# A change to a kernel

A Trainium2 kernel in raw Bass. Each change is traced through the code before it is run; then its result is given, and at the end why.

## The inputs

From the reference program:

~~~python
kernel_name = 'mk_flamingo_gated_d1_seqx_r8_3b777a'
~~~

The reference program's inputs, by name, type and shape:

~~~text
x: float32 [4, 256, 128]
ctx_2048: float32 [4, 256, 256]
mask_BxS2_fk1: float32 [4, 256]
g_xattn: float32 [1]
g_ffn: float32 [1]
L0_xattn_W_src: float32 [256, 256]
L0_xattn_b_src: float32 [256]
L0_xattn_W_tgt: float32 [128, 128]
L0_xattn_b_tgt: float32 [128]
L0_xattn_W_out: float32 [128, 256]
L0_xattn_b_out: float32 [128]
L0_ffn_router_w: float32 [128, 8]
L0_ffn_router_b: float32 [8]
L0_ffn_w1: float32 [8, 128, 1024]
L0_ffn_b1: float32 [8, 1024]
L0_ffn_w2: float32 [8, 512, 128]
L0_ffn_b2: float32 [8, 128]
~~~

## The kernel

This version passes the check below. Parts that the changes do not touch are left out, as marked.

~~~python
import concourse.bass as bass
from concourse import mybir
from contextlib import ExitStack
B, S, D, F = 4, 256, 128, 256
H, HD = 8, 16
HP = 32
G, HG = 2, 4
P = 128
N = B * S
NT = N // P
E, HID = 8, 512
ROUTED = NT + E - 1
HC = HID // P
PAY = D + 1
EPS = 1e-5
MASKED = -2.0 ** 100
NOWHERE = 4 * N
A_ID, A_WK, A_BQK, A_MASK, A_GATES, A_END = 0, 128, 640, 644, 652, 654
B_WQ, B_RW, B_RB, B_TRI, B_THR, B_PRI, B_ROW, B_TILE, B_TROW = 0, 256, 264, 272, 400, 464, 472, 488, 608
B_END = 623
WARM_UP, FFN_WARM_UP = 58, 56
VPAD_SET, QBD_SET, FILL_SET, ALL_SET = 5, 6, 8, 12
C_WV, C_WOX, C_WOA, C_BV, C_BO, C_END = 0, 256, 384, 512, 640, 768
assert B_TROW + ROUTED == B_END
def build(nc, x, ctxT, mask_row, key_mask, query_mask, pack_a, pack_b, pack_c, w1, b1, w2, b2, out):
    f32, f32r, bf16, i32 = mybir.dt.float32, mybir.dt.float32r, mybir.dt.bfloat16, mybir.dt.int32
    ALU, ACT, AX = mybir.AluOpType, mybir.ActivationFunctionType, mybir.AxisListType
    ds = bass.ds
    slots = nc.dram_tensor("slots", (E * N + P, PAY), f32).ap()
    x1_dram = nc.dram_tensor("x1_dram", (N, D), f32).ap()
    with ExitStack() as ctx:
        def sb(name, shape, dt=f32):
            return ctx.enter_context(nc.sbuf_tensor(name, shape, dt))
        def sem(name):
            return ctx.enter_context(nc.semaphore(name))
        a_sb = sb("a_sb", [P, A_END])
        ident = a_sb[:, A_ID:A_ID + P]
        b_sb = sb("b_sb", [P, B_END])
        wq_sb = b_sb[:, B_WQ:B_WQ + G * P]
        rw_sb, rb_sb = b_sb[:, B_RW:B_RW + E], b_sb[:, B_RB:B_RB + E]
        c_sb = sb("c_sb", [P, C_END])
        wv_sb = c_sb[:, C_WV:C_WV + 2 * D].rearrange("p (f d) -> p f d", f=2)
        wox_sb, woa_sb = c_sb[:, C_WOX:C_WOX + D], c_sb[:, C_WOA:C_WOA + D]
        bv_sb, bo_sb = c_sb[:, C_BV:C_BV + D], c_sb[:, C_BO:C_BO + D]
        maskcol_sb = sb("maskcol_sb", [P, NT])
        tg = sb("tg", [P, 2])
        warm = sb("warm", [1, 2])
        w1_sb = sb("w1_sb", [P, E * 2 * HID])
        w2_sb = sb("w2_sb", [P, E * HC * D])
        b2_sb = sb("b2_sb", [P, E * D])
        tri_bf = sb("tri_bf", [P, P], bf16)
        ones_bf = sb("ones_bf", [P, P], bf16)
        ones_f = sb("ones_f", [P, E])
        stats = sb("stats", [P, NT, 6])
        mv = sb("mv", [P, NT, 2])
        veps = sb("veps", [P, NT])
        rstd = sb("rstd", [P, NT])
        stats2 = sb("stats2", [P, NT, 6])
        mv2 = sb("mv2", [P, NT, 2])
        veps2 = sb("veps2", [P, NT])
        rstd2 = sb("rstd2", [P, NT])
        half_neg = sb("half_neg", [P, NT])
        xnT = sb("xnT", [P, N])
        k1 = sb("k1", [P, G, N])
        q1 = sb("q1", [P, G, N])
        k1r = sb("k1r", [P, G, N], f32r)
        q1r = sb("q1r", [P, G, N], f32r)
        vpad = sb("vpad", [P, NT, H, HP])
        negmax = sb("negmax", [P, 2, G, 2, P])
        q2 = sb("q2", [P, 2, G, S])
        x1 = sb("x1", [P, NT, D])
        qbd = sb("qbd", [P, 2, G, HG, S])
        probs = sb("probs", [P, G, 2, HG, S])
        o_sb = sb("o_sb", [P, G * S])
        rec = sb("rec", [P, 4, HG])
        attn = sb("attn", [P, 2, G, HG * HD])
        attnT = sb("attnT", [P, S])
        bot = sb("bot", [P, D])
        pay = sb("pay", [P, NT, PAY])
        xn2T = sb("xn2T", [P, S])
        xb = sb("xb", [P, NT, D])
        early = sb("early", [P, E * 2 * HID])
        b1_sb = early
        taken = [0]
        def carve(*shape):
            n = 1
            for d in shape:
                n *= d
            v = early[:, taken[0]:taken[0] + n]
            taken[0] += n
            return v.rearrange("p (a b) -> p a b", a=shape[0]) if len(shape) == 2 else v
        ctx_sb, maskkq, xn, x_sb = carve(2, N), carve(2, N), carve(NT, D), carve(NT, D)
        bmv = carve(NT, D)
        wk_sb = a_sb[:, A_WK:A_WK + 2 * G * P].rearrange("p (f o) -> p f o", f=2)
        bqk_sb = a_sb[:, A_BQK:A_BQK + 2 * G].rearrange("p (s g) -> p s g", s=2)
        assert taken[0] <= E * 2 * HID
        mask4, masked4 = [probs[0:HG, g, 0, :, :].rearrange("p j t -> p (j t)") for g in range(2)]
        gsb, asb = k1[:, 0, :].rearrange("p (a b) -> p a b", a=2), k1[:, 1, :].rearrange("p (a b) -> p a b", a=2)
        sg, u = q1[:, 0, :].rearrange("p (a b) -> p a b", a=2), q1[:, 1, :].rearrange("p (a b) -> p a b", a=2)
        gT = xb[:, :, :].rearrange("p t d -> p (t d)").rearrange("p (a b) -> p a b", a=2)
# ... lines 101 to 106 left out
        before = sb("before", [P, NT + 1, E], bf16)
# ... lines 108 to 110 left out
        posf = sb("posf", [P, 2])
        base_bf = sb("base_bf", [1, 2, E], bf16)
        placed = sb("placed", [P, 2, E])
        pos = sb("pos", [P, NT], i32)
        past = sb("past", [P, ROUTED, E])
        npast = sb("npast", [P, ROUTED])
        expert = sb("expert", [P, ROUTED], i32)
        skip = sb("skip", [P, E])
        skipped = sb("skipped", [P, ROUTED, E])
        rowsum = sb("rowsum", [P, ROUTED])
        rowplus = sb("rowplus", [P, ROUTED])
        first_row = sb("first_row", [P, ROUTED], i32)
        fill = sb("fill", [P, PAY])
        xs = sb("xs", [P, 2, PAY])
        ids = sb("ids", [P, ROUTED], i32)
        x1g = sb("x1g", [P, 2, D])
        xT = sb("xT", [P, 2, P])
        yb = sb("yb", [P, 2, D])
        res = sb("res", [P, 2, D])
        bank = [ctx.enter_context(nc.psum_tensor(f"bank{i}", [P, 512], f32)) for i in range(8)]
        x_in, mask_in, a_in, b_in, c_in = map(sem, "x_in mask_in a_in b_in c_in".split())
        w1_in, w2_in, b1_in = map(sem, "w1_in w2_in b1_in".split())
        pool_set, chain, bot_rdy, achain = map(sem, "pool_set dve_step bot_rdy act_step".split())
        masked_rdy, var_rdy, rstd_rdy, xn_rdy = map(sem, "masked_rdy var_rdy rstd_rdy xn_rdy".split())
        ctx_in, kmask_in, qmask_in, masked_in = [[sem(f"{name}{half}") for half in range(2)] for name in
                                                 "ctx_in kmask_in qmask_in masked_in".split()]
        xnT_ps, xnT_rdy, kq_ps, kq_rdy, kqr_rdy, v_ps, v_rdy, bmv_rdy, tg_rdy, xb_rdy = map(
            sem, "xnT_ps xnT_rdy kq_ps kq_rdy kqr_rdy v_ps v_rdy bmv_rdy tg_rdy xb_rdy".split())
        s1_ps, max_rdy, mt_ps, q2_rdy, qbd_rdy, s2_ps, exp_rdy, av_ps, o_rdy = map(
            sem, "s1_ps max_rdy mt_ps q2_rdy qbd_rdy s2_ps exp_rdy av_ps o_rdy".split())
        sum_ps, attn_rdy, proj_ps, var2_rdy, rstd2_rdy, xn2_rdy, xn2T_ps, xn2T_rdy, lg_ps, lg_rdy, hot_rdy = map(
            sem, "sum_ps attn_rdy proj_ps var2_rdy rstd2_rdy xn2_rdy xn2T_ps xn2T_rdy lg_ps lg_rdy hot_rdy".split())
        rank_ps, pos_rdy, expert_rdy, row_rdy, filled, id_rdy, sent, b2t_rdy, x1_rdy, x1_out, maskcol_rdy, col_rdy = map(
            sem, "rank_ps pos_rdy expert_rdy row_rdy filled id_rdy sent b2t_rdy x1_rdy x1_out maskcol_rdy col_rdy".split())
        oT_ps, norm_rdy, aT_ps = map(sem, "oT_ps norm_rdy aT_ps".split())
        ids_rdy, yb_rdy, x1g_clear = map(sem, "ids_rdy yb_rdy x1g_clear".split())
        x1g_in = [sem("x1g_in0"), sem("x1g_in1")]
        xs_in = [sem("xs_in0"), sem("xs_in1")]
        out_done = [sem("out_done0"), sem("out_done1")]
        xT_ps, xT_rdy, hg_ps, ha_ps, g_rdy, a_rdy, sg_rdy, u_rdy, gT_ps, gT_rdy, y_ps, fin_rdy = map(
            sem, "xT_ps xT_rdy hg_ps ha_ps g_rdy a_rdy sg_rdy u_rdy gT_ps gT_rdy y_ps fin_rdy".split())
        block = ctx.enter_context(nc.Block())
        STEPS = range(-2, ROUTED + 1)
        def is_tile(i):
            return 0 <= i < ROUTED
        def columns(half):
            return slice(half * 512, half * 512 + 512)
        @block.sync
        def _(sp):
            def load_context(half):
                sp.dma_start(ctx_sb[:, :, columns(half)],
                             ctxT.rearrange("(f p) t -> p f t", p=P)[:, :, columns(half)]).then_inc(ctx_in[half], 16)
            sp.dma_start(x_sb, x.rearrange("(t p) d -> p t d", p=P)).then_inc(x_in, 16)
            sp.dma_start(maskkq[:, 0, columns(0)], key_mask[:, columns(0)]).then_inc(kmask_in[0], 16)
            load_context(0)
            sp.wait_ge(kmask_in[0], 16)
            sp.dma_start(b_sb[:, :], pack_b).then_inc(b_in, 16)
            sp.dma_start(maskkq[:, 1, columns(0)], query_mask[:, columns(0)]).then_inc(qmask_in[0], 16)
# ... lines 169 to 173 left out
            sp.wait_ge(masked_rdy, 1)
            sp.dma_start(maskkq[HD + 1::HP, 0, columns(1)], masked4[:, columns(1)]).then_inc(masked_in[1], 16)
            sp.dma_start(w1_sb[:, :].rearrange("p (e f) -> p e f", e=E), w1.rearrange("e p f -> p e f")).then_inc(w1_in, 16)
            sp.dma_start(w2_sb[:, :].rearrange("p (e c d) -> p e c d", e=E, c=HC),
# ... lines 178 to 181 left out
            sp.dma_start(b1_sb[:, :], b1.rearrange("e f -> (e f)").partition_broadcast(P)).then_inc(b1_in, 16)
            sp.dma_start(b2_sb[:, :], b2.rearrange("e f -> (e f)").partition_broadcast(P)).then_inc(b1_in, 16)
            for b in range(B):
                sp.wait_ge(x1_rdy, b + 1)
                sp.dma_start(x1_dram[b * S:(b + 1) * S, :].rearrange("(t p) d -> p t d", p=P),
                             x1[:, 2 * b:2 * b + 2, :]).then_inc(x1_out, 16)
            sp.wait_ge(row_rdy, 1)
            rows = [sp.value_load(first_row[0:1, i:i + 1], min_val=0, max_val=E * N) for i in range(2)]
            sp.wait_ge(sent, 16 * NT)
            for i in range(ROUTED):
                if i >= 2:
                    rows.append(sp.value_load(first_row[0:1, i:i + 1], min_val=0, max_val=E * N))
                    sp.wait_ge(xT_ps, i - 1)
                    sp.wait_ge(ids_rdy, i - 1)
                sp.dma_start(xs[:, i % 2, :], slots[ds(rows[i], P), :]).then_inc(xs_in[i % 2], 16)
            for par in range(2):
                sp.wait_ge(out_done[par], 16 * ((ROUTED + 1 - par) // 2))
        @block.gpsimd
        def _(pool):
            nc.gpsimd.memset(ones_bf[:, :], 1.0).then_inc(pool_set, 1)
            nc.gpsimd.memset(half_neg[:, :], -0.5).then_inc(pool_set, 1)
            nc.gpsimd.memset(negmax[:, :, :, :, :], 0.0).then_inc(pool_set, 1)
            nc.gpsimd.memset(vpad[:, :, :, HD:HD + 1], 1.0).then_inc(pool_set, 1)
            nc.gpsimd.memset(vpad[:, :, :, HD + 1:HP], 0.0).then_inc(pool_set, 1)
            pool.wait_ge(pool_set, 2)
            pool.wait_ge(var_rdy, 1)
            for t in (0, 4):
                nc.gpsimd.tensor_tensor(rstd[:, t:t + 4], veps[:, t:t + 4], half_neg[:, t:t + 4], ALU.pow).then_inc(rstd_rdy, 1)
            nc.gpsimd.memset(qbd[:, :, :, :, :], 0.0).then_inc(pool_set, 1)
            nc.gpsimd.memset(fill[:, 0:D], 0.0).then_inc(pool_set, 1)
            nc.gpsimd.iota(fill[:, D:PAY].bitcast(i32), pattern=[[0, 1]], base=NOWHERE,
                           channel_multiplier=0).then_inc(pool_set, 1)
            nc.gpsimd.iota(pay[:, :, D:PAY].bitcast(i32), pattern=[[P, NT], [0, 1]], base=0,
                           channel_multiplier=1).then_inc(id_rdy, 1)
            nc.gpsimd.memset(x1g[:, :, :], 0.0).then_inc(x1g_clear, 1)
            nc.gpsimd.memset(before[:, 0, :], 0.0).then_inc(pool_set, 1)
            nc.gpsimd.memset(ones_f[:, :], 1.0).then_inc(pool_set, 1)
            pool.wait_ge(a_in, 16)
            nc.gpsimd.tensor_copy(maskcol_sb[:, :], a_sb[:, A_MASK:A_MASK + NT]).then_inc(maskcol_rdy, 1)
            pool.wait_ge(c_in, 16)
            pool.wait_ge(maskcol_rdy, 1)
            nc.gpsimd.tensor_tensor(bmv, bv_sb.unsqueeze(1).broadcast_to([P, NT, D]),
                                    maskcol_sb[:, :].unsqueeze(2).broadcast_to([P, NT, D]), ALU.mult).then_inc(bmv_rdy, 1)
            pool.wait_ge(tg_rdy, 1)
            nc.gpsimd.tensor_scalar(bot[:, :], bo_sb, tg[:, 0:1], None, ALU.mult).then_inc(bot_rdy, 1)
            pool.wait_ge(bot_rdy, 1)
            pool.wait_ge(x_in, 16)
            nc.gpsimd.tensor_tensor(xb[:, :, :], x_sb, bot[:, :].unsqueeze(1).broadcast_to([P, NT, D]), ALU.add).then_inc(xb_rdy, 1)
            pool.wait_ge(pool_set, FILL_SET)
            pool.dma_start(slots.rearrange("(i p) d -> p i d", p=P),
                           fill[:, :].unsqueeze(1).broadcast_to([P, E * N // P + 1, PAY])).then_inc(filled, 16)
            pool.wait_ge(b_in, 16)
            nc.gpsimd.tensor_copy(tri_bf[:, :], b_sb[:, B_TRI:B_TRI + P]).then_inc(pool_set, 1)
            nc.gpsimd.tensor_copy(base_bf[:, :, :], b_sb[0:1, B_ROW:B_ROW + 2 * E].rearrange("p (t e) -> p t e", t=2)
                                  ).then_inc(pool_set, 1)
            def scatter_rows(b):
                pool.wait_ge(pos_rdy, b + 1)
                for t in range(2 * b, 2 * b + 2):
                    pool.indirect_dma_start(out=slots, out_offset=bass.IndirectOffsetOnAxis(ap=pos[:, t:t + 1], axis=0),
                                            in_=pay[:, t, :], in_offset=None).then_inc(sent, 16)
            for b in range(B):
                if b >= 2:
                    scatter_rows(b - 2)
                pool.wait_ge(var2_rdy, b + 1)
                nc.gpsimd.tensor_tensor(rstd2[:, 2 * b:2 * b + 2], veps2[:, 2 * b:2 * b + 2], half_neg[:, 0:2],
                                        ALU.pow).then_inc(rstd2_rdy, 1)
                if b == 0:
                    pool.wait_ge(b1_in, 32)
                    nc.gpsimd.tensor_scalar(b2_sb[:, :], b2_sb[:, :], tg[:, 1:2], None, ALU.mult).then_inc(b2t_rdy, 1)
                    pool.wait_ge(filled, 16)
                    pool.wait_ge(id_rdy, 1)
# ... lines 253 to 264 left out
                if is_tile(i):
                    pool.wait_ge(ids_rdy, i + 1)
                    pool.indirect_dma_start(out=x1g[:, i % 2, :], out_offset=None, in_=x1_dram,
                                            in_offset=bass.IndirectOffsetOnAxis(ap=ids[:, i:i + 1], axis=0),
                                            bounds_check=N - 1, oob_is_err=False).then_inc(x1g_in[i % 2], 16)
        @block.scalar
        def _(act):
            act.dma_start(mask4[:, :], mask_row.partition_broadcast(HG)).then_inc(mask_in, 16)
            act.wait_ge(pool_set, 1)
            nc.scalar.activation(warm[:, 0:1], ones_bf[0:1, 0:1], ACT.Exp).then_inc(achain, 1)
            act.dma_start(a_sb[:, :], pack_a).then_inc(a_in, 16)
            act.wait_ge(masked_rdy, 1)
            act.wait_ge(kmask_in[0], 16)
            act.dma_start(maskkq[HD + 1::HP, 0, columns(0)], masked4[:, columns(0)]).then_inc(masked_in[0], 16)
            def copy_xnT(half):
                act.wait_ge(xnT_ps, half + 1)
                nc.scalar.activation(xnT[:, columns(half)], bank[XNT_BANK[half]][:, :], ACT.Copy).then_inc(xnT_rdy, 1)
            def round_blocks(first, last):
                for n in range(first, last):
                    side, g, half = BLOCKS[n]
                    src, dst = ((k1, k1r), (q1, q1r))[side]
                    act.wait_ge(kq_rdy, n + 1)
                    nc.scalar.activation(dst[:, g, columns(half)], src[:, g, columns(half)], ACT.Copy).then_inc(kqr_rdy, 1)
            copy_xnT(0)
            round_blocks(0, 4)
            copy_xnT(1)
            act.wait_ge(a_in, 16)
            nc.scalar.activation(tg[:, :], a_sb[:, A_GATES:A_GATES + 2], ACT.Tanh).then_inc(tg_rdy, 1)
            act.wait_ge(pool_set, QBD_SET)
            def spread_queries(b, heads):
                act.wait_ge(q2_rdy, b + 1)
                if b >= 2:
                    act.wait_ge(s2_ps, 8 * (b - 1))
                for j in heads:
                    nc.scalar.activation(qbd[HP * j:HP * (j + 1), b % 2, :, j, :], q2[HP * j:HP * (j + 1), b % 2, :, :],
                                         ACT.Copy).then_inc(qbd_rdy, 1)
            def exponentials(b, g, ns):
                if b >= 1:
                    act.wait_ge(av_ps, 2 * (b - 1) + g + 1)
                for n in ns:
                    st, hf = n // 2, n % 2
                    m = 8 * b + 4 * g + n
                    act.wait_ge(s2_ps, m + 1)
                    nc.scalar.activation(probs[:, g, st, 2 * hf:2 * hf + 2, :].rearrange("p j t -> p (j t)"),
                                         bank[4 + m % 2][:, :], ACT.Exp, scale=HD ** -0.5).then_inc(exp_rdy, 1)
            spread_queries(0, range(HG))
            round_blocks(4, 7)
            for b in range(B + 2):
                if b < B:
                    exponentials(b, 0, [0, 1])
                if b >= 2:
                    act.wait_ge(xn2T_ps, b - 1)
                    nc.scalar.activation(xn2T[:, :], bank[1][:, 0:S], ACT.Copy).then_inc(xn2T_rdy, 1)
                if b < B:
                    exponentials(b, 0, [2, 3])
                if b == 0:
                    round_blocks(7, 8)
                elif b + 1 < B:
                    spread_queries(b + 1, [0, 1])
                if b < B:
                    exponentials(b, 1, [0, 1])
                if b == 0:
                    spread_queries(1, [0, 1])
                if 1 <= b <= B:
                    act.wait_ge(aT_ps, b)
                    if b >= 2:
                        act.wait_ge(proj_ps, b - 1)
                    nc.scalar.activation(attnT[:, :], bank[7][:, 0:S], ACT.Copy).then_inc(attn_rdy, 1)
                if b < B:
                    exponentials(b, 1, [2, 3])
                if b + 1 < B:
                    spread_queries(b + 1, [2, 3])
                if b < B:
                    act.wait_ge(av_ps, 2 * b + 2)
                    if b >= 1:
                        act.wait_ge(oT_ps, b)
                    nc.scalar.activation(o_sb[:, :], bank[6][:, :], ACT.Copy).then_inc(o_rdy, 1)
            nc.scalar.activation(warm[:, 1:2], ones_bf[0:1, 0:1], ACT.Sigmoid).then_inc(achain, 1)
            for s in STEPS:
                i = s + 2
                if is_tile(i):
                    act.wait_ge(xT_ps, i + 1)
                    if i >= 2:
                        act.wait_ge(ha_ps, i - 1)
                    nc.scalar.activation(xT[:, i % 2, :], bank[4][:, 0:P], ACT.Copy).then_inc(xT_rdy, 1)
                i = s + 1
                if is_tile(i):
                    act.wait_ge(g_rdy, i + 1)
                    if i >= 2:
                        act.wait_ge(u_rdy, i - 1)
                    nc.scalar.activation(sg[:, i % 2, :], gsb[:, i % 2, :], ACT.Sigmoid).then_inc(sg_rdy, 1)
                i = s
                if is_tile(i):
                    act.wait_ge(gT_ps, i + 1)
                    if i >= 2:
                        act.wait_ge(y_ps, i - 1)
                    nc.scalar.activation(gT[:, i % 2, :], bank[5][:, :], ACT.Copy).then_inc(gT_rdy, 1)
        @block.vector
        def _(dve):
            linked = [0]
            def link(ins):
                ins.then_inc(chain, 1)
                linked[0] += 1
                dve.wait_ge(chain, linked[0])
# ... lines 369 to 379 left out
            link(last)
            nc.vector.tensor_scalar(veps[:, :], mv[:, :, 1], EPS, None, ALU.add).then_inc(var_rdy, 1)
            def keys_queries(n):
                side, g, half = BLOCKS[n]
                cols = slice(half * 512, half * 512 + 512)
                dve.wait_ge(kq_ps, n + 1)
                dve.wait_ge((masked_in, qmask_in)[side][half], 16)
                nc.vector.scalar_tensor_tensor((k1, q1)[side][:, g, cols], bank[KQ_BANK[n]][:, :],
                                               bqk_sb[:, 1 - side, g:g + 1], maskkq[:, side, cols],
                                               ALU.add, ALU.mult).then_inc(kq_rdy, 1)
            def masked_values(half):
                dve.wait_ge(bmv_rdy, 1)
                dve.wait_ge(v_ps, half + 1)
                for t in range(4 * half, 4 * half + 4):
                    nc.vector.scalar_tensor_tensor(vpad[:, t, :, 0:HD],
                                                   bank[V_BANK[t // 4]][:, t % 4 * D:t % 4 * D + D].rearrange("p (h d) -> p h d", h=H),
                                                   maskcol_sb[:, t:t + 1], bmv[:, t, :].rearrange("p (h d) -> p h d", h=H),
                                                   ALU.mult, ALU.add).then_inc(v_rdy, 1)
            def maxima(b, g, heads=range(HG)):
                if b >= 2 and g == 0:
                    dve.wait_ge(mt_ps, b - 1)
                for j in heads:
                    dve.wait_ge(s1_ps, (2 * b + g) * HG + j + 1)
                    nc.vector.tensor_reduce(negmax[:, b % 2, g, :, HP * j + HD], bank[j][:, :].rearrange("p (t s) -> p t s", t=2),
                                            AX.X, ALU.max, negate=True).then_inc(max_rdy, 1)
            def shift_queries(b):
                dve.wait_ge(mt_ps, b + 1)
                if b >= 2:
                    dve.wait_ge(qbd_rdy, HG * (b - 1))
                nc.vector.tensor_tensor(q2[:, b % 2, :, :], q1[:, :, b * S:(b + 1) * S],
                                        bank[3][:, :].rearrange("p (g t) -> p g t", g=G), ALU.add).then_inc(q2_rdy, 1)
            def normalise(b):
                dve.wait_ge(oT_ps, b + 1)
                o = bank[7][:, :].rearrange("p (n j c) -> p n j c", n=4, j=HG)
                link(nc.vector.reciprocal(rec[:, :, :], o[:, :, :, HD]))
                if b >= 1:
                    dve.wait_ge(aT_ps, b)
                for g in range(G):
                    nc.vector.tensor_tensor(attn[:, :, g, :].rearrange("p t (j d) -> p t j d", j=HG),
                                            o[:, 2 * g:2 * g + 2, :, 0:HD],
                                            rec[:, 2 * g:2 * g + 2, :].unsqueeze(3).broadcast_to([P, 2, HG, HD]),
                                            ALU.mult).then_inc(norm_rdy, 1)
            def residual(b):
                dve.wait_ge(proj_ps, b + 1)
                dve.wait_ge(xb_rdy, 1)
                nc.vector.scalar_tensor_tensor(x1[:, 2 * b:2 * b + 2, :],
                                               bank[7][:, 0:2 * D].rearrange("p (t d) -> p t d", t=2), tg[:, 0:1],
                                               xb[:, 2 * b:2 * b + 2, :], ALU.mult, ALU.add).then_inc(x1_rdy, 1)
                dve.wait_ge(x1_rdy, b + 1)
                nc.vector.bn_stats(stats2[:, 2 * b, :], x1[:, 2 * b, :]).then_inc(chain, 1)
                linked[0] += 1
                link(nc.vector.bn_stats(stats2[:, 2 * b + 1, :], x1[:, 2 * b + 1, :]))
                nc.vector.bn_aggr(mv2[:, 2 * b, :], stats2[:, 2 * b, :])
                link(nc.vector.bn_aggr(mv2[:, 2 * b + 1, :], stats2[:, 2 * b + 1, :]))
                nc.vector.tensor_scalar(veps2[:, 2 * b:2 * b + 2], mv2[:, 2 * b:2 * b + 2, 1], EPS, None,
                                        ALU.add).then_inc(var2_rdy, 1)
            def second_norm(b):
                dve.wait_ge(rstd2_rdy, b + 1)
                for t in range(2 * b, 2 * b + 2):
                    nc.vector.tensor_scalar(pay[:, t, 0:D], x1[:, t, :], mv2[:, t, 0:1], rstd2[:, t:t + 1],
                                            ALU.subtract, ALU.mult).then_inc(xn2_rdy, 1)
            def route(b):
                dve.wait_ge(lg_ps, b + 1)
                nc.vector.tensor_tensor(lg[:, :, :], bank[2][:, 0:2 * E].rearrange("p (t e) -> p t e", t=2),
                                        rb_sb[:, :].unsqueeze(1).broadcast_to([P, 2, E]), ALU.add).then_inc(lg_rdy, 1)
                dve.wait_ge(lg_rdy, b + 1)
                link(nc.vector.tensor_reduce(lmax[:, :], lg[:, :, :], AX.X, ALU.max))
                link(nc.vector.tensor_tensor(hit[:, :, :], lg[:, :, :], lmax[:, :].unsqueeze(2).broadcast_to([P, 2, E]), ALU.is_equal))
                link(nc.vector.tensor_tensor(key[:, :, :], hit[:, :, :],
                                             b_sb[:, B_PRI:B_PRI + E].unsqueeze(1).broadcast_to([P, 2, E]), ALU.mult))
                link(nc.vector.tensor_reduce(kmax[:, :], key[:, :, :], AX.X, ALU.max))
                nc.vector.tensor_tensor(onehot[:, 2 * b:2 * b + 2, :], key[:, :, :],
                                        kmax[:, :].unsqueeze(2).broadcast_to([P, 2, E]), ALU.is_equal).then_inc(hot_rdy, 1)
            def places(b):
                dve.wait_ge(hot_rdy, b + 1)
                for t in range(2 * b, 2 * b + 2):
                    nc.vector.tensor_tensor(before[:, t + 1, :], before[:, t, :], onehot[:, t, :], ALU.add).then_inc(col_rdy, 1)
                    dve.wait_ge(col_rdy, t + 1)
                dve.wait_ge(rank_ps, b + 1)
                link(nc.vector.tensor_tensor(placed[:, :, :], bank[2][:, 32:32 + 2 * E].rearrange("p (t e) -> p t e", t=2), onehot[:, 2 * b:2 * b + 2, :], ALU.mult))
                link(nc.vector.tensor_reduce(posf[:, :], placed[:, :, :], AX.X, ALU.add))
                nc.vector.tensor_copy(pos[:, 2 * b:2 * b + 2], posf[:, :]).then_inc(pos_rdy, 1)
# ... lines 462 to 469 left out
            keys_queries(3)
            dve.wait_ge(pool_set, VPAD_SET)
            maxima(0, 0)
            maxima(0, 1)
# ... lines 474 to 525 left out
            def dve_expert(i):
                return dve.value_load(expert[0:1, i:i + 1], min_val=0, max_val=E - 1)
            e = [dve_expert(0)]
            for s in STEPS:
# ... lines 530 to 551 left out
                if is_tile(i):
# ... lines 553 to 559 left out
                    nc.vector.tensor_tensor(res[:, i % 2, :], yb[:, i % 2, :], x1g[:, i % 2, :],
                                            ALU.add).then_inc(fin_rdy, 1)
        @block.tensor
        def _(pe):
            def warm_up(products):
                for n in range(products):
                    nc.tensor.matmul(bank[1][:, 0:P], ones_bf[:, :], ones_bf[:, :], start=True, stop=True)
            pe.wait_ge(pool_set, 1)
            warm_up(WARM_UP)
            def project(n):
                side, g, half = BLOCKS[n]
                cols = slice(half * 512, half * 512 + 512)
                if side == 0:
                    for f in range(2):
                        mm = nc.tensor.matmul(bank[KQ_BANK[n]][:, :], wk_sb[:, f, g * P:(g + 1) * P], ctx_sb[:, f, cols],
                                              start=f == 0, stop=f == 1)
                else:
                    mm = nc.tensor.matmul(bank[KQ_BANK[n]][:, :], wq_sb[:, g * P:(g + 1) * P], xnT[:, cols], start=True, stop=True)
                mm.then_inc(kq_ps, 1)
            def transpose_xn(half):
                for t in range(4 * half, 4 * half + 4):
                    pe.wait_ge(xn_rdy, t + 1)
                    mm = nc.tensor.transpose(bank[XNT_BANK[half]][:, t % 4 * P:t % 4 * P + P], xn[:, t, :], ident)
                mm.then_inc(xnT_ps, 1)
            def project_values(half):
                pe.wait_ge(kq_rdy, (3, 8)[half])
                for t in range(4 * half, 4 * half + 4):
                    for f in range(2):
                        mm = nc.tensor.matmul(bank[V_BANK[half]][:, t % 4 * D:t % 4 * D + D], ctx_sb[:, f, t * P:(t + 1) * P],
                                              wv_sb[:, f, :], start=f == 0, stop=f == 1)
                mm.then_inc(v_ps, 1)
            pe.wait_ge(a_in, 16)
            pe.wait_ge(ctx_in[0], 16)
# ... lines 593 to 596 left out
            pe.wait_ge(xnT_rdy, 1)
            project(2)
            project(3)
            pe.wait_ge(kq_rdy, 1)
            transpose_xn(1)
            def scores_for_max(b, groups=range(G)):
                for g in groups:
                    n = 2 * b + g
                    for tt in range(2):
                        for j in range(HG):
                            if tt == 0 and n >= 1:
                                pe.wait_ge(max_rdy, (n - 1) * HG + j + 1)
                            if tt == 0 and g == 0 and j == 2 and b >= 4:
                                pe.wait_ge(pos_rdy, b - 3)
                            if tt == 0 and g == 0 and j == 3 and b >= 1:
                                pe.wait_ge(q2_rdy, b)
                            q0 = b * S + tt * P
                            mm = nc.tensor.matmul(bank[j][:, tt * S:(tt + 1) * S], q1r[HP * j:HP * (j + 1), g, q0:q0 + P],
                                                  k1r[HP * j:HP * (j + 1), g, b * S:(b + 1) * S], start=True, stop=True)
                            if tt == 1:
                                mm.then_inc(s1_ps, 1)
            def transpose_max(b):
                pe.wait_ge(max_rdy, 2 * HG * (b + 1))
                for g in range(G):
                    for tt in range(2):
                        c = (2 * g + tt) * P
                        mm = nc.tensor.transpose(bank[3][:, c:c + P], negmax[:, b % 2, g, tt, :], ident)
                mm.then_inc(mt_ps, 1)
            def scores(b, g, ns):
                pe.wait_ge(qbd_rdy, HG * (b + 1))
                for n in ns:
                    st, hf = n // 2, n % 2
                    m = 8 * b + 4 * g + n
                    if m >= 2:
                        pe.wait_ge(exp_rdy, m - 1)
                    k0 = b * S + st * P
                    nc.tensor.matmul(bank[4 + m % 2][:, :], k1[:, g, k0:k0 + P],
                                     qbd[:, b % 2, g, 2 * hf:2 * hf + 2, :].rearrange("p j t -> p (j t)"),
                                     start=True, stop=True).then_inc(s2_ps, 1)
            def values(b, g):
                if g == 0 and b >= 1:
                    pe.wait_ge(o_rdy, b)
                for st in range(2):
                    pe.wait_ge(exp_rdy, 8 * b + 4 * g + 2 * st + 2)
                    for j in range(HG):
                        mm = nc.tensor.matmul(bank[6][HP * j:HP * (j + 1), g * S:(g + 1) * S], vpad[:, 2 * b + st, HG * g + j, :],
                                              probs[:, g, st, j, :], start=st == 0, stop=st == 1)
                mm.then_inc(av_ps, 1)
            def transpose_output(b):
                pe.wait_ge(o_rdy, b + 1)
                if b >= 1:
                    pe.wait_ge(x1_rdy, b)
                else:
                    pe.wait_ge(v_rdy, NT)
                for n in range(4):
                    mm = nc.tensor.transpose(bank[7][:, n * P:(n + 1) * P], o_sb[:, n * P:(n + 1) * P], ident)
                mm.then_inc(oT_ps, 1)
            def transpose_attention(b):
                pe.wait_ge(norm_rdy, 2 * (b + 1))
                for tt in range(2):
                    mm = nc.tensor.transpose(bank[7][:, tt * P:(tt + 1) * P], attn[:, tt, :, :].rearrange("p g c -> p (g c)"), ident)
                mm.then_inc(aT_ps, 1)
            def output_projection(b):
                pe.wait_ge(attn_rdy, b + 1)
                for tt in range(2):
                    t0 = b * S + tt * P
                    o = bank[7][:, tt * D:(tt + 1) * D]
                    nc.tensor.matmul(o, xnT[:, t0:t0 + P], wox_sb, start=True, stop=False)
                    mm = nc.tensor.matmul(o, attnT[:, tt * P:(tt + 1) * P], woa_sb, start=False, stop=True)
                mm.then_inc(proj_ps, 1)
            def transpose_norm(b):
                pe.wait_ge(xn2_rdy, 2 * (b + 1))
                pe.wait_ge(max_rdy, 2 * HG * min(b + 4, B))
                for tt in range(2):
                    mm = nc.tensor.transpose(bank[1][:, tt * P:tt * P + P], pay[:, 2 * b + tt, 0:D], ident)
                mm.then_inc(xn2T_ps, 1)
            def router(b):
                pe.wait_ge(xn2T_rdy, b + 1)
                for tt in range(2):
                    mm = nc.tensor.matmul(bank[2][:, tt * E:(tt + 1) * E], xn2T[:, tt * P:(tt + 1) * P], rw_sb,
                                          start=True, stop=True)
                mm.then_inc(lg_ps, 1)
            def ranks(b):
                pe.wait_ge(pool_set, ALL_SET)
                pe.wait_ge(lg_rdy, b + 1)
                r = bank[2][:, 32:32 + 2 * E].rearrange("p (t e) -> p t e", t=2)
                nc.tensor.matmul(r, ones_bf[0:1, :], base_bf[0:1, :, :], start=True, stop=False)
                pe.wait_ge(hot_rdy, b + 1)
                nc.tensor.matmul(r, tri_bf[:, :], onehot[:, 2 * b:2 * b + 2, :], start=False, stop=False)
                pe.wait_ge(col_rdy, 2 * b + 1)
                mm = nc.tensor.matmul(r, ones_bf[:, :], before[:, 2 * b:2 * b + 2, :], start=False, stop=True)
                if b == B - 1:
                    pe.wait_ge(col_rdy, NT)
                    mm = nc.tensor.matmul(bank[0][:, 0:E], ones_bf[:, :], before[:, NT, :], start=True, stop=True)
                mm.then_inc(rank_ps, 1)
            pe.wait_ge(ctx_in[1], 16)
            pe.wait_ge(kq_rdy, 2)
# ... lines 694 to 706 left out
            for b in range(B):
                scores(b, 0, [0, 1])
                if b >= 2:
                    transpose_norm(b - 2)
                scores(b, 0, [2])
                if b >= 2:
                    router(b - 2)
                scores(b, 0, [3])
                if b == 0:
                    pe.wait_ge(kq_rdy, 7)
                    project(7)
                    scores_for_max(1, [1])
                elif b + 1 < B:
                    transpose_max(b + 1)
                if b >= 1:
# ... lines 722 to 724 left out
                if b >= 2:
                    ranks(b - 2)
                scores(b, 1, [0, 1])
                if b == 0:
                    transpose_max(1)
# ... lines 730 to 733 left out
                if b + 2 < B:
                    scores_for_max(b + 2, [0])
                scores(b, 1, [2, 3])
                if b == 0:
                    project_values(1)
# ... lines 739 to 753 left out
            def pe_expert(i):
                return pe.value_load(expert[0:1, i:i + 1], min_val=0, max_val=E - 1)
# ... lines 756 to 758 left out
            for s in STEPS:
                i = s + 2
                if is_tile(i):
                    pe.wait_ge(xs_in[i % 2], 16 * (i // 2 + 1))
                    if i >= 1:
                        pe.wait_ge(xT_rdy, i)
                    nc.tensor.transpose(bank[4][:, 0:P], xs[:, i % 2, 0:D], ident).then_inc(xT_ps, 1)
                i = s + 1
                if is_tile(i):
                    pe.wait_ge(xT_rdy, i + 1)
                    if i >= 2:
                        pe.wait_ge(a_rdy, i - 1)
                    nc.tensor.matmul(bank[2 * (i % 2)][:, :], xT[:, i % 2, :], w1_sb[:, ds(e[i] * (2 * HID) + HID, HID)],
                                     start=True, stop=True).then_inc(hg_ps, 1)
                    nc.tensor.matmul(bank[2 * (i % 2) + 1][:, :], xT[:, i % 2, :], w1_sb[:, ds(e[i] * (2 * HID), HID)],
                                     start=True, stop=True).then_inc(ha_ps, 1)
                    if i + 1 < ROUTED:
                        e.append(pe_expert(i + 1))
                i = s
                if is_tile(i):
# ... lines 779 to 781 left out
                    for c in range(HC):
                        mm = nc.tensor.transpose(bank[5][:, c * P:(c + 1) * P], u[:, i % 2, c * P:(c + 1) * P], ident)
                    mm.then_inc(gT_ps, 1)
                i = s - 1
                if is_tile(i):
# ... lines 787 to 791 left out
                    for c in range(HC):
                        mm = nc.tensor.matmul(bank[6 + i % 2][:, 0:D], gT[:, i % 2, c * P:(c + 1) * P],
                                              w2_sb[:, ds(e[i] * (HC * D) + c * D, D)], start=c == 0, stop=c == HC - 1)
                    mm.then_inc(y_ps, 1)
BLOCKS = [(0, 0, 0), (0, 1, 0), (1, 0, 0), (1, 1, 0), (0, 0, 1), (0, 1, 1), (1, 0, 1), (1, 1, 1)]
KQ_BANK = [4, 5, 6, 7, 5, 7, 7, 7]
XNT_BANK = [0, 4]
V_BANK = [6, 7]
def pad_heads(a):
    import numpy as np
    a = a.reshape(a.shape[:-1] + (H, HD))
    return np.concatenate([a, np.zeros(a.shape[:-1] + (HP - HD,), a.dtype)], -1).reshape(a.shape[:-2] + (H * HP,))
def shape_constants():
    import numpy as np
    f = np.float32
    c = np.zeros((P, B_END - B_TRI), f)
    o = -B_TRI
    c[:, o + B_TRI:o + B_TRI + P] = np.triu(np.ones((P, P), f), 1)
    c[:, o + B_THR:o + B_THR + E * E] = np.tile(np.arange(E) * P, E)
    c[:, o + B_PRI:o + B_PRI + E] = E - np.arange(E)
    c[:, o + B_ROW:o + B_ROW + 2 * E] = np.tile(np.arange(E) * N, 2)
    c[:, o + B_TILE:o + B_TROW] = np.repeat(np.arange(ROUTED), E)
    c[:, o + B_TROW:o + B_END] = np.arange(ROUTED) * P
    return c
def kernel(x, ctx_2048, mask_BxS2_fk1, g_xattn, g_ffn, L0_xattn_W_src, L0_xattn_b_src, L0_xattn_W_tgt, L0_xattn_b_tgt,
# ... lines 817 to 823 left out
    w_src, b_src, w_out = a(L0_xattn_W_src), a(L0_xattn_b_src), a(L0_xattn_W_out)
    row = np.arange(P) % HP
    key_mask, query_mask = np.zeros((P, N), np.float32), np.zeros((P, N), np.float32)
    key_mask[row < HD], key_mask[row == HD] = mask, 1
    query_mask[row < HD], query_mask[row == HD + 1] = mask, 1
    bq = pad_heads(a(L0_xattn_b_tgt)).reshape(G, P).T.copy()
    bk = pad_heads(b_src[:D]).reshape(G, P).T.copy()
    bq[row == HD + 1] = 1
    bk[(row == HD) | (row == HD + 1)] = 1
    def by_rows(m):
        return m.reshape(-1, P, m.shape[1]).transpose(1, 0, 2).reshape(P, -1)
    def on_all(v):
        return np.broadcast_to(v, (P, v.size))
# ... lines 837 to 850 left out
    args = [nc.dram_tensor(k, v.shape, mybir.dt.from_np(v.dtype), kind="ExternalInput").ap() for k, v in arrays.items()]
    out = nc.dram_tensor("out_0", (N, D), mybir.dt.float32, kind="ExternalOutput").ap()
# ... lines 853 to 856 left out
~~~

## The check

Each version is built for the chip and then run in the instruction-level simulator with its race detector on. The run must end, and the outputs must be finite and agree with the reference within bounds. A version can fail by a data race, a semaphore race, a deadlock, NaN or inf, wrong values, a read of memory that it has not written, or a refusal by the build. The simulator fills memory that was never written with NaN and refuses most reads of bytes that still belong to an earlier tile.

## Change 1, to the kernel above

~~~diff
--- before.py
+++ after.py
@@ -19,7 +19,7 @@
 B_WQ, B_RW, B_RB, B_TRI, B_THR, B_PRI, B_ROW, B_TILE, B_TROW = 0, 256, 264, 272, 400, 464, 472, 488, 608
 B_END = 623
 WARM_UP, FFN_WARM_UP = 58, 56
-VPAD_SET, QBD_SET, FILL_SET, ALL_SET = 5, 6, 8, 12
+VPAD_SET, FILL_SET, ALL_SET = 5, 7, 11
 C_WV, C_WOX, C_WOA, C_BV, C_BO, C_END = 0, 256, 384, 512, 640, 768
 assert B_TROW + ROUTED == B_END
 def build(nc, x, ctxT, mask_row, key_mask, query_mask, pack_a, pack_b, pack_c, w1, b1, w2, b2, out):
@@ -69,7 +69,6 @@
         negmax = sb("negmax", [P, 2, G, 2, P])
         q2 = sb("q2", [P, 2, G, S])
         x1 = sb("x1", [P, NT, D])
-        qbd = sb("qbd", [P, 2, G, HG, S])
         probs = sb("probs", [P, G, 2, HG, S])
         o_sb = sb("o_sb", [P, G * S])
         rec = sb("rec", [P, 4, HG])
@@ -136,8 +135,8 @@
                                                  "ctx_in kmask_in qmask_in masked_in".split()]
         xnT_ps, xnT_rdy, kq_ps, kq_rdy, kqr_rdy, v_ps, v_rdy, bmv_rdy, tg_rdy, xb_rdy = map(
             sem, "xnT_ps xnT_rdy kq_ps kq_rdy kqr_rdy v_ps v_rdy bmv_rdy tg_rdy xb_rdy".split())
-        s1_ps, max_rdy, mt_ps, q2_rdy, qbd_rdy, s2_ps, exp_rdy, av_ps, o_rdy = map(
-            sem, "s1_ps max_rdy mt_ps q2_rdy qbd_rdy s2_ps exp_rdy av_ps o_rdy".split())
+        s1_ps, max_rdy, mt_ps, q2_rdy, s2_ps, exp_rdy, av_ps, o_rdy = map(
+            sem, "s1_ps max_rdy mt_ps q2_rdy s2_ps exp_rdy av_ps o_rdy".split())
         sum_ps, attn_rdy, proj_ps, var2_rdy, rstd2_rdy, xn2_rdy, xn2T_ps, xn2T_rdy, lg_ps, lg_rdy, hot_rdy = map(
             sem, "sum_ps attn_rdy proj_ps var2_rdy rstd2_rdy xn2_rdy xn2T_ps xn2T_rdy lg_ps lg_rdy hot_rdy".split())
         rank_ps, pos_rdy, expert_rdy, row_rdy, filled, id_rdy, sent, b2t_rdy, x1_rdy, x1_out, maskcol_rdy, col_rdy = map(
@@ -207,7 +206,6 @@
             pool.wait_ge(var_rdy, 1)
             for t in (0, 4):
                 nc.gpsimd.tensor_tensor(rstd[:, t:t + 4], veps[:, t:t + 4], half_neg[:, t:t + 4], ALU.pow).then_inc(rstd_rdy, 1)
-            nc.gpsimd.memset(qbd[:, :, :, :, :], 0.0).then_inc(pool_set, 1)
             nc.gpsimd.memset(fill[:, 0:D], 0.0).then_inc(pool_set, 1)
             nc.gpsimd.iota(fill[:, D:PAY].bitcast(i32), pattern=[[0, 1]], base=NOWHERE,
                            channel_multiplier=0).then_inc(pool_set, 1)
@@ -290,14 +288,6 @@
             copy_xnT(1)
             act.wait_ge(a_in, 16)
             nc.scalar.activation(tg[:, :], a_sb[:, A_GATES:A_GATES + 2], ACT.Tanh).then_inc(tg_rdy, 1)
-            act.wait_ge(pool_set, QBD_SET)
-            def spread_queries(b, heads):
-                act.wait_ge(q2_rdy, b + 1)
-                if b >= 2:
-                    act.wait_ge(s2_ps, 8 * (b - 1))
-                for j in heads:
-                    nc.scalar.activation(qbd[HP * j:HP * (j + 1), b % 2, :, j, :], q2[HP * j:HP * (j + 1), b % 2, :, :],
-                                         ACT.Copy).then_inc(qbd_rdy, 1)
             def exponentials(b, g, ns):
                 if b >= 1:
                     act.wait_ge(av_ps, 2 * (b - 1) + g + 1)
@@ -307,7 +297,6 @@
                     act.wait_ge(s2_ps, m + 1)
                     nc.scalar.activation(probs[:, g, st, 2 * hf:2 * hf + 2, :].rearrange("p j t -> p (j t)"),
                                          bank[4 + m % 2][:, :], ACT.Exp, scale=HD ** -0.5).then_inc(exp_rdy, 1)
-            spread_queries(0, range(HG))
             round_blocks(4, 7)
             for b in range(B + 2):
                 if b < B:
@@ -319,12 +308,8 @@
                     exponentials(b, 0, [2, 3])
                 if b == 0:
                     round_blocks(7, 8)
-                elif b + 1 < B:
-                    spread_queries(b + 1, [0, 1])
                 if b < B:
                     exponentials(b, 1, [0, 1])
-                if b == 0:
-                    spread_queries(1, [0, 1])
                 if 1 <= b <= B:
                     act.wait_ge(aT_ps, b)
                     if b >= 2:
@@ -332,8 +317,6 @@
                     nc.scalar.activation(attnT[:, :], bank[7][:, 0:S], ACT.Copy).then_inc(attn_rdy, 1)
                 if b < B:
                     exponentials(b, 1, [2, 3])
-                if b + 1 < B:
-                    spread_queries(b + 1, [2, 3])
                 if b < B:
                     act.wait_ge(av_ps, 2 * b + 2)
                     if b >= 1:
@@ -405,7 +388,7 @@
             def shift_queries(b):
                 dve.wait_ge(mt_ps, b + 1)
                 if b >= 2:
-                    dve.wait_ge(qbd_rdy, HG * (b - 1))
+                    dve.wait_ge(s2_ps, 8 * (b - 1))
                 nc.vector.tensor_tensor(q2[:, b % 2, :, :], q1[:, :, b * S:(b + 1) * S],
                                         bank[3][:, :].rearrange("p (g t) -> p g t", g=G), ALU.add).then_inc(q2_rdy, 1)
             def normalise(b):
@@ -623,16 +606,17 @@
                         mm = nc.tensor.transpose(bank[3][:, c:c + P], negmax[:, b % 2, g, tt, :], ident)
                 mm.then_inc(mt_ps, 1)
             def scores(b, g, ns):
-                pe.wait_ge(qbd_rdy, HG * (b + 1))
+                pe.wait_ge(q2_rdy, b + 1)
                 for n in ns:
                     st, hf = n // 2, n % 2
                     m = 8 * b + 4 * g + n
                     if m >= 2:
                         pe.wait_ge(exp_rdy, m - 1)
                     k0 = b * S + st * P
-                    nc.tensor.matmul(bank[4 + m % 2][:, :], k1[:, g, k0:k0 + P],
-                                     qbd[:, b % 2, g, 2 * hf:2 * hf + 2, :].rearrange("p j t -> p (j t)"),
-                                     start=True, stop=True).then_inc(s2_ps, 1)
+                    for j in range(2 * hf, 2 * hf + 2):
+                        mm = nc.tensor.matmul(bank[4 + m % 2][:, j % 2 * S:(j % 2 + 1) * S], k1[HP * j:HP * (j + 1), g, k0:k0 + P],
+                                              q2[HP * j:HP * (j + 1), b % 2, g, :], start=True, stop=True)
+                    mm.then_inc(s2_ps, 1)
             def values(b, g):
                 if g == 0 and b >= 1:
                     pe.wait_ge(o_rdy, b)
~~~

### Trace

1. The hunks in order.
 - Constants: `QBD_SET` goes, `FILL_SET` 8→7, `ALL_SET` 12→11; semaphore `pool_set`.
 - The buffer `qbd` is removed.
 - The semaphore `qbd_rdy` is removed.
 - The Pool memset of `qbd` and its `pool_set` increment are removed.
 - ACT loses the `QBD_SET` wait, `spread_queries` and its four call sites.
 - DVE `shift_queries` waits on `s2_ps` at 8(b-1) instead of `qbd_rdy` at 4(b-1).
 - PE `scores` waits on `q2_rdy` at b+1. It replaces one 128-row matmul of 512 columns by two 32-row matmuls of 256 columns, reading `k1` and `q2`, both into `bank[4 + m % 2]`.

2. Do the `pool_set` counts still fit? The increments in order are `ones_bf` 1, `half_neg` 2, `negmax` 3, the two `vpad` memsets 4 and 5, `fill` memset 6, `fill` iota 7, `before` 8, `ones_f` 9, `tri_bf` 10, `base_bf` 11. `VPAD_SET` 5 covers `negmax` and `vpad`. `FILL_SET` 7 covers both halves of `fill`. `ALL_SET` 11 is the total, so `pe.wait_ge(pool_set, ALL_SET)` can be met and covers all of them. The counts close.

3. Which waits left with `spread_queries`? They were `q2_rdy` at b+1, now taken by PE directly, and `s2_ps` at 8(b-1), which guarded `qbd` against overwriting. The `QBD_SET` wait guarded only the zeroed blocks of `qbd`. The zeros are no longer needed, because a contraction over rows 32j to 32j+31 alone gives head j's product. Rows 18 to 31 of each head were already in the old product, so no new operand row is drawn in.

4. Is `q2` protected against being overwritten? `shift_queries(b)` writes `q2[:, b % 2]`. The preceding user of that half is now `scores(b-2)`, whose products are m = 8(b-2) to 8(b-2)+7. The last brings `s2_ps` to 8(b-1).
 - b=2 waits for 8: all of batch 0.
 - b=3 waits for 16: all of batch 1.
 - b=0 and b=1 touch each half for the first time.
 The increment sits on the second matmul of each pair. The Trainium skill's TensorE page says matmuls complete in program order, so it stands for both. This write-after-read is closed.

5. Can that wait deadlock? `shift_queries(b+1)` first waits for `mt_ps` at b+2. For b≥1, `transpose_max(b+1)` is issued by PE after `scores(b, 0, [3])`, hence after all of `scores(b-1)`. The `s2_ps` value of 8b is therefore already implied by `mt_ps`. Nothing new can be waited for in a circle. The DVE call sites are left out, but this holds wherever they stand.

6. Is `scores(0)` still ordered after ACT's read of bank 4? `copy_xnT(1)` reads `bank[XNT_BANK[1]]`, which is bank 4. Formerly ACT issued it before the first `qbd_rdy`, so the removed wait implied it. Now `q2_rdy` 1 alone does not visibly imply it. `project(6)` is query block (1, 0, 1), which reads the second half of `xnT`, the output of that copy. No `project(6)` is printed from the start of the b loop to `project(7)`, which is fed through `pe.wait_ge(kq_rdy, 7)`; so block 6 was projected in the left-out lines before the loop. Its `xnT` read needs the copy done. The line carrying that wait is left out, so no fault can be rested here. Banks 5 and 7 belong to DVE's `keys_queries` reads in the same left-out stretch.

7. Are `k1` and `q2` written before PE reads them? DVE writes `q2` and increments `q2_rdy` on that instruction. `k1` is written by DVE's `keys_queries`, with `kq_rdy`, before the scores can have their maxima, since ACT rounds `k1` into `k1r` for `scores_for_max`. `q2_rdy` b+1 follows `mt_ps`, which follows `max_rdy`, which follows those roundings. The chain reaches both operands.

8. Are shapes legal? Both operands begin at partition 32j with 32 rows, j in 0 to 3, so the row tiles are (0,0), (32,0), (64,0), (96,0). `k1` gives 128 stationary columns, `q2` 256 moving columns, and the output is [128, 256] f32. Two outputs fill columns 0-255 and 256-511 of one 2 KiB bank. The column layout matches the old `p j t` order, so `exponentials` reads the same places. Each matmul has `start=True` and nothing accumulates; the second one clearing the first one's bits does not alter its data.

9. Can the two products of one pair run together? For hf=0 the pair is j=0 (row group 0-31) and j=1 (32-63). For hf=1 it is j=2 and j=3. With b=0, g=0, n=0: m=0, both write `bank[4]`, all 128 partitions, columns 0-255 and 256-511. No wait stands between the two inside `for j in range(2 * hf, 2 * hf + 2)`. The TensorE page says matmuls on distinct row groups run concurrently, starting about 4 ns apart. Ordered completion does not prevent that overlap.

10. Does disjointness of columns save it? The PSUM page says different row tiles may not access the same bank at once, and that software must synchronise them. It reports that two TensorE writes from different row tiles of one tiling mode into one bank and quadrant raise `PSUM_COLLISION`, at four or more fp32 columns per matmul. Here there are 256 columns and all four quadrants are shared. Columns do not help, since collisions are counted by bank and quadrant.

11. Compare neighbours on PE. `scores_for_max` also uses row tiles 32j, yet sends head j to `bank[j]`; its tt=0 and tt=1 products for a bank share one row tile. `values` sends four outputs into `bank[6]`, but by partitions `HP * j`, which are column tiles with different quadrants. Neither pattern excuses the new pair. The middle trip m=13 (b=1, g=1, n=1, hf=1) puts j=2 and j=3 into `bank[5]`; the last, m=31, does the same. `pe.wait_ge(exp_rdy, m - 1)` orders a product after ACT's reading of an earlier product, but not the two matmuls of one pair against each other.

12. Weighing: counts, `q2` reuse, deadlock and values close. The remaining fault is the unordered pair of row-tile writes into one bank, met at the first product m=0 and in every later one. The forecast is a PSUM bank conflict reported as a data race. The uncertainty is whether the detector treats two row tiles of one engine as concurrent; the arithmetic itself would come out right.

Verdict before the run: it fails with a data race (chance of passing: 22 in 100).

### Result

The version failed with a data race.

~~~text
PsumBankConflict: PSUM bank conflict (core 0): PE WRITE(bank4) and the earlier PE WRITE(bank4) both use PSUM bank 4, partitions 0-31, and nothing orders them: the earlier instruction is PE instruction #114 and engine PE is only synchronized with PE instructions through #104. PSUM collision: two Tensor Engine matmuls from different row tiles (stationary operands at SBUF partitions 0 and 32, tiling mode 32x128) write the same PSUM bank quadrant (partitions 0-127 and 0-127) without ordering. The PE array runs different row tiles of one tiling mode concurrently; on trn2 this is NRT error 1004 (PSUM_COLLISION) at 4 or more fp32 columns per matmul and silently wrong sums at 1-2 columns.
Prior Instruction I-1912 :  PE Matmult wait:S[q2_rdy]>=1 out=[dt.float32@bank4_set:[[512, 128], [1, 256]]] in=[dt.float32@q2_set:[[1024, 32], [1, 256]], dt.float32@k1_set:[[2048, 32], [1, 128]]] start_tensor_calc=True stop_tensor_calc=True tile_size=(32, 128) tile_position=(0, 0) 
Current Instruction I-1913 :  PE Matmult out=[dt.float32@bank4_set+256:[[512, 128], [1, 256]]] in=[dt.float32@q2_set+32768:[[1024, 32], [1, 256]], dt.float32@k1_set+65536:[[2048, 32], [1, 128]]] start_tensor_calc=True stop_tensor_calc=True tile_size=(32, 128) tile_position=(32, 0)  update:S[s2_ps]++1
~~~

## Trying a fix

Steps 9 and 10 found this: I-1912 and I-1913 are heads j=0 and j=1 of m=0, row tiles (0, 0) and (32, 0), both writing `bank4` with only `q2_rdy` awaited. Each bank filling needs one row tile, so a product should hold one head and both key blocks.

~~~diff
--- before.py
+++ after.py
@@ -293,9 +293,8 @@
                     act.wait_ge(av_ps, 2 * (b - 1) + g + 1)
                 for n in ns:
-                    st, hf = n // 2, n % 2
                     m = 8 * b + 4 * g + n
                     act.wait_ge(s2_ps, m + 1)
-                    nc.scalar.activation(probs[:, g, st, 2 * hf:2 * hf + 2, :].rearrange("p j t -> p (j t)"),
-                                         bank[4 + m % 2][:, :], ACT.Exp, scale=HD ** -0.5).then_inc(exp_rdy, 1)
+                    nc.scalar.activation(probs[:, g, :, n, :], bank[4 + m % 2][:, :].rearrange("p (s t) -> p s t", s=2),
+                                         ACT.Exp, scale=HD ** -0.5).then_inc(exp_rdy, 1)
             round_blocks(4, 7)
             for b in range(B + 2):
@@ -609,12 +608,11 @@
                 pe.wait_ge(q2_rdy, b + 1)
                 for n in ns:
-                    st, hf = n // 2, n % 2
                     m = 8 * b + 4 * g + n
                     if m >= 2:
                         pe.wait_ge(exp_rdy, m - 1)
-                    k0 = b * S + st * P
-                    for j in range(2 * hf, 2 * hf + 2):
-                        mm = nc.tensor.matmul(bank[4 + m % 2][:, j % 2 * S:(j % 2 + 1) * S], k1[HP * j:HP * (j + 1), g, k0:k0 + P],
-                                              q2[HP * j:HP * (j + 1), b % 2, g, :], start=True, stop=True)
+                    for st in range(2):
+                        k0 = b * S + st * P
+                        mm = nc.tensor.matmul(bank[4 + m % 2][:, st * S:(st + 1) * S], k1[HP * n:HP * (n + 1), g, k0:k0 + P],
+                                              q2[HP * n:HP * (n + 1), b % 2, g, :], start=True, stop=True)
                     mm.then_inc(s2_ps, 1)
             def values(b, g):
@@ -622,5 +620,5 @@
                     pe.wait_ge(o_rdy, b)
                 for st in range(2):
-                    pe.wait_ge(exp_rdy, 8 * b + 4 * g + 2 * st + 2)
+                    pe.wait_ge(exp_rdy, 8 * b + 4 * g + 4)
                     for j in range(HG):
                         mm = nc.tensor.matmul(bank[6][HP * j:HP * (j + 1), g * S:(g + 1) * S], vpad[:, 2 * b + st, HG * g + j, :],
~~~

Both writes of a product now share row tile 32n. The next head in that bank is product m+2, which waits for the exponential of m. Counts of `s2_ps` and `exp_rdy` stay; `values` waits for all four heads, a count it already needed at st=1, so no new cycle arises. The risks are the strided `probs` output and an early bank handover in left-out lines that the first fault hid. Both look small. Chance of passing: 84 in 100.

The patched version passed the check.

The run confirms that the patch cures the fault; the patched version was not run on a chip. "Each bank filling needs one row tile" is too strong: a semaphore wait between the two matmuls would also order them. The patch gives up the overlap within a pair, and the st=0 products of `values` now wait for four exponentials instead of two. No run tested the three hunks separately.

## Why change 1 failed

The rule is in the Trainium skill's PSUM page: two different row tiles may not write one bank × quadrant at the same time, and disjoint columns do not help. Before the change, a single matmul over all 128 partitions filled the bank, so there was only one row tile. A chip would be harmed: the page measured error 1004 at four or more fp32 columns per matmul, and here there are 256.

The trace in hindsight. The forecast was right, and steps 9 and 10 decided it; both hold. The message settles the doubt in step 12 about the detector. Recounted: `pool_set` totals 11, the `q2` wait is 8 at b=2 and 16 at b=3, and m=13 and m=31 both use `bank[5]` for heads 2 and 3. The patched version keeps those totals and waits and passes, which bears out that they close. Step 6 rested on left-out lines and said so; step 7's ordering of `kq_rdy` leans partly on left-out DVE and PE lines. Step 3 is too narrow where it says that the `QBD_SET` wait guarded only the zeroed blocks: the Pool memset covered all of `qbd`, so the wait also kept that memset from overwriting ACT's copies. Both needs went away with the buffer, so the verdict is not affected.

To carry over. When one full-height matmul is split into row tiles by the operands' start partition, check that no two different row tiles of one tiling mode write the same PSUM bank and quadrant without a wait or an explicit drain between them, even at disjoint columns.
